# Two top-2 mixture-of-experts layers around a recurrent token-mixing attention layer

A Trainium2 kernel in raw Bass, and a series of changes to it. Each change is traced through the code, then its result is given.

For 16 sequences of 512 tokens the kernel runs a first expert layer, a recurrent attention layer with a decayed scan, and a second expert layer, each behind a normalisation. A Python plan simulates the five queues once, and each engine then emits its tasks in that planned order with explicit semaphore waits whose counts come from the same order. PE multiplies fp16 high and low halves into eight PSUM banks, ACT and DVE evacuate them, Pool handles scatters, gathers and small power operations, and SP issues loads and transposing fetches. Expert rows travel through DRAM: scattered by expert, fetched in quads of four 128-row blocks, multiplied, stored to `ys` and gathered back. Rings of SBUF slots and PSUM banks are reused only after waits on the previous owner's readers.

## The inputs

The reference program's inputs, by name, type and shape:

~~~text
L0_attn_x: float32 [16, 512, 256]
L0_attn_time_mix_k: float32 [1, 1, 256]
L0_attn_time_mix_v: float32 [1, 1, 256]
L0_attn_time_mix_r: float32 [1, 1, 256]
L0_attn_time_decay: float32 [16, 16]
L0_attn_time_first: float32 [16, 16]
L0_attn_Wk: float32 [256, 256]
L0_attn_Wv: float32 [256, 256]
L0_attn_Wr: float32 [256, 256]
L0_attn_Wo: float32 [256, 256]
L0_attn_ln_g: float32 [256]
L0_attn_ln_b: float32 [256]
L0_ffn_gate_weight: float32 [8, 256]
L0_ffn_w_gate: float32 [8, 128, 256]
L0_ffn_w_up: float32 [8, 128, 256]
L0_ffn_w_down: float32 [8, 256, 128]
L0_ffn_ws_gate: float32 [256, 256]
L0_ffn_ws_up: float32 [256, 256]
L0_ffn_ws_down: float32 [256, 256]
~~~

## The kernel

This version passes the check below. Parts that the changes do not touch are left out, as marked.

~~~python
from contextlib import ExitStack
import concourse.bass as bass
from concourse import mybir
F32 = mybir.dt.float32
F16 = mybir.dt.float16
U32 = mybir.dt.uint32
I32 = mybir.dt.int32
ALU = mybir.AluOpType
ACT = mybir.ActivationFunctionType
AX = mybir.AxisListType
P = 128
EPS = 1e-5
TOPK = 2
ROUTE_SCALE = 2.5
W_SCALE = 256.0
W_UNSCALE = 1.0 / W_SCALE
NSEQ, T, C = 16, 512, 256
NE, NSH = 8, 2
NCH = NSH + NE
KC, NT = C // P, T // P
GU = 2 * KC * P
CW = GU + C
SIZES = {"A": (2, 4, 5, 5), "B": (5, 5, 4, 2)}
assert all(sum(sizes) == NSEQ for sizes in SIZES.values())
GROUPS = {f: range(len(SIZES[f])) for f in SIZES}
MEMBERS = {(f, g): range(sum(SIZES[f][:g]), sum(SIZES[f][:g + 1])) for f in SIZES for g in GROUPS[f]}
MOST = max(max(sizes) for sizes in SIZES.values())
BLOCKS = {fg: len(m) * T * TOPK // P + NE for fg, m in MEMBERS.items()}
QUADS = {fg: n // 4 for fg, n in BLOCKS.items()}
assert all(n % 4 == 0 and n <= P for n in BLOCKS.values())
REGION = MOST * T + P
X_ROWS = NE * REGION + P
EARLY = 4
MIX_K, MIX_V, MIX_R, DECAY, FIRST, LN_G, LN_B = range(7)
N_ROWS, N_XT, N_XQ, N_Y, N_HID, N_XC = 3, 2, 3, 2, 2, 2
N_BANKS, N_OUT = 6, 2
HALVES = 2
GATE_0, UP_0, GATE_1, UP_1, DOWN = range(5)
SPLITS = ((0, NSH), (NSH, NSH + 4), (NSH + 4, NCH))
def group_of(f, s):
    return next(g for g in GROUPS[f] if s in MEMBERS[f, g])
def first_of(f, s):
    return MEMBERS[f, group_of(f, s)][0] == s
class Plan:
    WINDOW, FULL, BESIDE = 3.413, 0.75, 0.9
    RINGS = ("xt", "xq", "rows", "hid", "y")
    BEHIND = {"top2": "weights", "choose": "places", "route_exp": "weights"}
    def __init__(self):
        self.tasks, self.after, self.urgency, self.begun, self.not_before = {}, {}, {}, {}, {}
        self.slow, self.active, self.window, self.beside = True, 0.0, 0, 0.0
        self.engines = {e: [] for e in ("pe", "act", "dve", "pool", "sp")}
    def add(self, engine, name, key, us, urgency, after=(), lag=0.1, not_before=0.0):
        self.tasks[name, key] = engine, us, lag
        self.not_before[name, key] = not_before
        self.after[name, key] = [a for a in after if a is not None]
        self.urgency[name, key] = urgency
    def enter(self, window):
        while self.window < window:
            self.slow, self.active = self.active < self.FULL * self.WINDOW, 0.0
            self.window += 1
    def products(self, begin, us):
# ... lines 62 to 74 left out
    def run(self, takes, frees, follows):
# ... lines 76 to 95 left out
        while events:
# ... lines 97 to 109 left out
            for e in order:
# ... lines 111 to 157 left out
                self.begun[k] = now
                _, us, lag = self.tasks[k]
                if e == "pe":
                    us = self.products(now, us)
# ... lines 162 to 164 left out
                events.append((now + us, None))
                events.append((now + us + lag, k))
        missing = [k for k in self.tasks if k not in over]
        assert not missing, missing[:20]
        return order, has, had, turn, max(over.values())
def schedule():
    plan = Plan()
    add = plan.add
    PACE = 36.0
    FIRST_A = 15.8
    FIRST_T = 144.0
    A_LEAD = 265.4
    A_GAP = 28.5
    E_LEAD = 83.5
    B_LAG = 88.6
    EB_LAG = 29.5
    E_GAP = 4.9
    EB_GAP = 4.2
    G_LAG = 137.7
    t_at = {s: FIRST_T + PACE * s for s in range(NSEQ)}
    a_at = {s: FIRST_A + 11.0 * s if group_of("A", s) < 2 else
            t_at[MEMBERS["A", group_of("A", s)][0]] - A_LEAD + A_GAP * (s - MEMBERS["A", group_of("A", s)][0])
            for s in range(NSEQ)}
    b_at = {s: t_at[s] + B_LAG for s in range(NSEQ)}
    add("act", "w_hi", (0, 0), 0.3, -9, lag=14.0)
    add("dve", "w_lo", (0, 0), 0.3, -9, [("w_hi", (0, 0))])
    last_split = 0
    for i, at in ((1, 2.0), (2, 24.0), (3, 40.0)):
        add("act", "w_hi", (i, 0), 2.6, at, [("w_hi", (last_split, 0))])
        add("dve", "w_lo", (i, 0), 3.2, at, [("w_hi", (i, 0)), ("w_lo", (last_split, 0))])
        last_split = i
    add("act", "w_hi", (4, 0), 5.0, 60, [("w_hi", (3, 0))])
    add("dve", "w_lo", (4, 0), 5.2, 60, [("w_hi", (4, 0)), ("w_lo", (3, 0))])
    add("pe", "o_bias", (), 0.9, 62, [("w_hi", (4, 0))])
    add("act", "o_bias_out", (), 0.4, 63, [("o_bias", ())])
    add("dve", "o_scale", (), 0.7, 63, [("o_bias", ()), ("w_lo", (4, 0))])
# ... lines 201 to 203 left out
    add("dve", "w_lo", (5, 0), 0.7, 67, [("w_hi", (5, 0))])
    def back(name, s, *more):
        return (name, (s - 1, *more)) if s > 0 else None
    def moments(n, s, at, after):
        add("dve", "stats", (n, s), 2.1, at, after + [("rstd", (n, s - 1)) if s else None],
            not_before=at - 5 if n == "1" and group_of("A", s) >= 2 else 0.0)
        add("pool", "rstd", (n, s), 1.4, at + 2, [("stats", (n, s)), ("norm", (n, s - 1)) if s else None])
    def rows_of(f, s, n, at):
# ... lines 212 to 217 left out
        add("dve", "resid", (f, s), 1.32, at + 27, [("down", ("S", f, s, c)) for c in range(NSH)])
        add("pe", "router", (f, s), 0.6, at + 18, [("turn_rows", (f, s)), ("w_lo", (0, 0))])
        add("dve", "top2", (f, s), 1.55, at + 20, [("router", (f, s))])
        add("pool", "route_exp", (f, s), 1.7, at + 21, [("top2", (f, s))])
        add("dve", "choose", (f, s), 0.95, at + 22,
            [("top2", (f, s)), ("total", (f, group_of(f, s) - 1)) if s > 0 and first_of(f, s) else None])
        add("pe", "rank", (f, s), 0.4, at + 23, [("choose", (f, s))])
        add("dve", "weights", (f, s), 1.0, at + 25, [("route_exp", (f, s))])
        add("dve", "places", (f, s), 1.0, at + 24,
            [("rank", (f, s)), ("y_places", (f, group_of(f, s) - 1)) if s > 0 and first_of(f, s) else None])
        for j in range(NT):
            add("pool", "scatter", (f, s, j), 2.4, at + 26, [("places", (f, s))], lag=2.5)
    def chunk(what, f, a, b, at, after):
        key = (what, f, a, b)
        add("pe", "gate_up", key, 3.0 if what == "E" else 2.75, at, after)
        add("act", "silu", key, 0.6, at + 1.5, [("gate_up", key)])
        add("dve", "gated", key, 0.7, at + 2, [("silu", key)])
        add("act", "hidden_hi", key, 0.63, at + 3, [("gated", key)])
        add("dve", "hidden_lo", key, 0.72, at + 4, [("hidden_hi", key)])
        add("pe", "down", key, 1.45, at + 5, [("hidden_lo", key)])
    def experts(f, g, at, gap):
        rows = [(f, s) for s in MEMBERS[f, g]]
        add("pe", "total", (f, g), 0.1, at - 20, [("choose", rows[-1])])
        add("dve", "table", (f, g), 2.0, at - 19, [("total", (f, g))])
        add("pe", "table_turn", (f, g), 0.2, at - 18, [("table", (f, g))])
        add("dve", "table_out", (f, g), 0.2, at - 17, [("table_turn", (f, g))])
        add("dve", "y_places", (f, g), 1.6, at, [("table", (f, g)), ("places", rows[-1])])
        add("sp", "tails", (f, g), 5.2, at - 17, [("table", (f, g))], lag=2.0)
        scattered = [("scatter", (*fs, j)) for fs in rows for j in range(NT)]
        for q in range(QUADS[f, g]):
            add("sp", "fetch", (f, g, q), 5.7, at - 10 + gap * q,
                [("tails", (f, g)), ("table_out", (f, g))] + scattered, lag=1.8)
            key = ("E", f, g, q)
            chunk(*key, at + gap * q, [("fetch", (f, g, q)), ("w_lo", (3, 0))])
            add("act", "evac", key, 1.1, at + gap * q + 8, [("down", key)])
            add("act", "y_store", (f, g, q), 0.55, at + gap * q + 9, [("evac", key)], lag=3.6)
    def gathered(f, s, at):
        g = group_of(f, s)
        for h in range(HALVES):
            add("pool", "gather", (f, s, h), 4.9, at + h,
                [("y_store", (f, g, QUADS[f, g] - 1)), ("y_places", (f, g))], lag=2.0)
            add("dve", "combine", (f, s, h), 1.85, at + 8 + h, [("gather", (f, s, h)), ("resid", (f, s)),
                                                              ("weights", (f, s))])
    for s in range(NSEQ):
        at = a_at[s]
        if s < EARLY:
            add("sp", "load", (s,), 0.6, -20 + s, lag=4.0 + 3 * s)
        else:
            add("sp", "load", (s,), 0.6, at - 12, [("load", (s - 1,)), ("w_lo", (3, 0)) if s >= NSEQ // 2 else None],
                lag=4.0)
        moments("1", s, at, [("load", (s,))])
        rows_of("A", s, "1", at)
        at = t_at[s]
        gathered("A", s, at - 14)
        moments("2", s, at, [("combine", ("A", s, h)) for h in range(HALVES)])
        add("act", "norm", ("2", s), 2.1, at + 5, [("rstd", ("2", s)), ("bonus", (s - 1, KC - 1)) if s else None])
        add("pool", "bias", (s,), 2.5, at + 8, [("norm", ("2", s)), ("o_bias_out", ())])
        add("pe", "turn2", (s,), 1.05, at + 7, [("norm", ("2", s))])
        for m in range(KC):
            add("act", "turn_hi", (s, m), 0.6, at + 9 + m, [("turn2", (s,))] + ([("kv_proj", (s - N_XC, KC - 1))] if s >= N_XC else []))
            add("dve", "turn_lo", (s, m), 0.7, at + 10 + m, [("turn_hi", (s, m)), ("r_part", (s, m))])
        for m in range(KC):
            add("pe", "kv_proj", (s, m), 5.3, at + 13 + m,
                [("turn_lo", (s, k)) for k in range(KC)] + [("w_lo", (4, 0))]
                + ([("kv_proj", (s, m - 1))] if m else []))
            add("act", "k_copy", (s, m), 0.62, at + 20 + 2 * m,
                [("kv_proj", (s, m)), back("scan_turn", s), back("o_lo", s)])
            add("dve", "kv", (s, m), 0.7, at + 21 + 2 * m, [("k_copy", (s, m))])
            add("dve", "scan", (s, m), 1.22, at + 22 + 2 * m, [("kv", (s, m))])
            add("dve", "bonus", (s, m), 0.77, at + 23 + 2 * m, [("scan", (s, m))])
        for m in range(KC):
            add("act", "r_part", (s, m), 0.6, at + 9.5 + m, [("turn2", (s,)), ("turn_hi", (s, m)), back("receive", s)])
            add("dve", "r_mix", (s, m), 0.75, at + 14 + m, [("r_part", (s, m)), ("turn_lo", (s, m))])
            add("act", "mix_hi", (s, m), 0.6, at + 15 + m, [("r_mix", (s, m)), back("r_proj", s)])
            add("dve", "mix_lo", (s, m), 0.7, at + 16 + m, [("mix_hi", (s, m))])
        add("pe", "r_proj", (s,), 2.65, at + 21,
            [("kv_proj", (s, KC - 1))] + [("mix_lo", (s, m)) for m in range(KC)])
        for m in range(KC):
            add("act", "r_copy", (s, m), 0.62, at + 26, [("r_proj", (s,)), back("receive", s)])
        add("dve", "receive", (s,), 1.25, at + 28, [("bonus", (s, m)) for m in range(KC)]
            + [("r_copy", (s, m)) for m in range(KC)])
        add("pe", "scan_turn", (s,), 1.07, at + 30, [("receive", (s,))])
        add("act", "o_hi", (s,), 1.05, at + 30, [("receive", (s,)), back("out_proj", s)])
        add("dve", "o_lo", (s,), 1.3, at + 31, [("o_hi", (s,))])
        add("dve", "stats_o", (s,), 2.1, at + 32, [("scan_turn", (s,)), back("rstd_o", s)])
        add("pool", "rstd_o", (s,), 1.1, at + 34, [("stats_o", (s,)), back("out_resid", s)])
        add("pe", "out_proj", (s,), 2.7, at + 33, [("o_lo", (s,)), ("o_hi", (s,)), ("w_lo", (5, 0))])
        add("dve", "out_resid", (s,), 1.75, at + 37, [("rstd_o", (s,)), ("out_proj", (s,)), ("bias", (s,))])
# ... lines 306 to 332 left out
        def gone(taker, kind, b, count=1):
            done_of[taker, kind, b] = done_of.get((taker, kind, b), 0) + 1
            if done_of[taker, kind, b] == count:
                out.append((taker, kind, b))
# ... lines 337 to 387 left out
def program(nc, x, w_chunks, w_attn, w_router, channels, consts_in, xs, ys, out):
    order, has, had, streams, _ = schedule()
    nth = {}
    for tasks in order.values():
        seen = {}
        for name, key in tasks:
            seen[name] = nth[name, key] = seen.get(name, 0) + 1
    def val(name, *key, per=1, part=None):
        return (nth[name, key] - 1) * per + (per if part is None else part + 1)
    chunks = list(streams["chunks"])
# ... lines 398 to 404 left out
    with ExitStack() as ctx:
        def sb(name, shape, dt=F32):
            return ctx.enter_context(nc.sbuf_tensor(name, shape, dt))
        def sem(name):
            return ctx.enter_context(nc.semaphore(name))
        ps = ctx.enter_context(nc.psum_tensor("ps", [P, 8, 512], F32))
# ... lines 411 to 460 left out
        LNS = ("1", "2", "3", "o")
# ... lines 462 to 546 left out
        out_resid_done = sem("out_resid_done")
        def released(name, key, b):
            if name == "gate_up":
                return (silu_done, gated_done)[b], chunk_no[key] + 1
            if name == "down":
                if key[0] == "E":
                    return evac_done, val("evac", *key, per=2, part=b)
                return resid_done, val("resid", *key[1:3], per=2, part=b)
            if name == "turn2":
                return r_mixed, val("r_mix", *key, b)
            if name == "kv_proj":
                return (k_copied, kv_done)[b], val(("k_copy", "kv")[b], *key)
            if name == "r_proj":
                return r_copied, val("r_copy", *key, b)
            if name == "scan_turn":
                return stats_done["o"], val("stats_o", *key)
            if name == "out_proj":
                return out_resid_done, val("out_resid", *key, per=NT, part=2 * b + 1)
            if name == "router":
                return logits_out, val("top2", *key)
            if name == "rank":
                return place_done, val("places", *key)
            if name == "total":
                return table_step, val("table", *key, per=7, part=1)
            if name == "table_turn":
                return table_out, val("table_out", *key)
            return (bias_out, 1) if name == "o_bias" else (centered, 1)
        def uses(n, buf, of):
            return (n - buf + of - 1) // of
        def bank_of(name, key, b):
            return has[(name, key), "out" if name == "down" else "bank"][b] + (N_BANKS if name == "down" else 0)
        block = ctx.enter_context(nc.Block())
        @block.sync
        def _(sp):
            x_tok = x.rearrange("s (j p) c -> s p j c", p=P)
            out_tok = out.rearrange("s (j p) c -> s p j c", p=P)
            SP_ONLY = [mybir.EngineType.SP]
            def load(s):
                if s >= NSEQ // 2:
                    sp.wait_ge(w_split, 4)
                if s >= 4:
                    sp.wait_ge(x_in[s % 4], 16 * (s // 4))
                sp.dma_start(acc[:, s], x_tok[s]).then_inc(x_in[s % 4], 16)
            def turn_rows(f, s):
                n = row_no[f, s]
                sp.wait_ge(row_hi_done, val("row_hi", f, s))
                sp.wait_ge(row_lo_done, val("row_lo", f, s))
                if n >= N_XT:
                    old = row_sets[n - N_XT]
                    sp.wait_ge(up_done, chunk_no["S", *old, NSH - 1] + 1)
                    sp.wait_ge(router_done, val("router", *old))
                for j in range(NT):
                    sp.dma_start_transpose(xt[:, n % N_XT, :, j * P:(j + 1) * P],
                                           rows[:, n % N_ROWS, j, :]).then_inc(xt_in[n % N_XT], 16)
            def tails(f, g):
                sp.wait_ge(table_done, val("table", f, g))
                to = xs[f, g]
                at = nc.values_load_multi_w_load_instructions(
                    tail_at[0:1, :], engines=SP_ONLY, min_val=0, max_val=NE * REGION - P,
                    skip_runtime_bounds_check_because="counts are at most the group's tokens")[1]
                for e in range(NE):
                    sp.dma_start(to[bass.ds(at[e], P), :], zeros[:]).then_inc(tails_in, 16)
                sp.dma_start(to[NE * REGION:NE * REGION + P, :], zeros[:]).then_inc(tails_in, 16)
            def fetch(f, g, q):
                n = quad_no[f, g, q]
                if q == 0:
                    sp.wait_ge(table_out, val("table_out", f, g))
                    n_rows = row_no[f, MEMBERS[f, g][-1]] + 1
                    for b in range(N_ROWS):
                        sp.wait_ge(scattered[b], 16 * NT * TOPK * uses(n_rows, b, N_ROWS))
                    sp.wait_ge(tails_in, 16 * (NE + 1) * val("tails", f, g))
                at = nc.values_load_multi_w_load_instructions(
                    tab[f, g][0:1, 4 * q:4 * q + 4], engines=SP_ONLY, min_val=0, max_val=NE * REGION,
                    skip_runtime_bounds_check_because="the table is made of bounded counts")[1]
                if n >= N_XQ:
                    sp.wait_ge(up_done, chunk_no["E", *quads[n - N_XQ]] + 1)
                for i in range(4):
                    sp.dma_start_transpose(xq[:, n % N_XQ, :, i * P:(i + 1) * P],
                                           xs[f, g][bass.ds(at[i], P), :])\
                        .then_inc(xq_in[n % N_XQ], 16)
            def store(s):
                sp.wait_ge(combined, max(val("combine", "B", s, h) for h in range(HALVES)))
                sp.dma_start(out_tok[s], acc[:, s]).then_inc(stored, 16)
            do = {"load": load, "turn_rows": turn_rows, "tails": tails, "fetch": fetch, "store": store}
            tasks = order["sp"]
            load(0)
            sp.dma_start(r_stage[:], w_router).then_inc(router_in, 16)
            for i, (first, last) in enumerate(SPLITS):
                for c in range(first, last):
                    sp.dma_start(w_stage[:, c].rearrange("p u n -> p (u n)"), w_chunks[c]).then_inc(w_in[i], 16)
                if i + 1 < EARLY:
                    load(i + 1)
            sp.dma_start(a_stage, w_attn).then_inc(attn_in, 16)
            for name, key in tasks:
                if not (name == "load" and key[0] < EARLY):
                    do[name](*key)
            sp.wait_ge(stored, 16 * NSEQ)
        @block.gpsimd
        def _(pool):
# ... lines 646 to 666 left out
            def rstd_o(s):
                pool.wait_ge(var_done["o"], s + 1)
                if s > 0:
                    pool.wait_ge(out_resid_done, val("out_resid", s - 1, per=NT))
                g.tensor_tensor(rstd_t["o"][:], var_eps["o"][:], neg_half[:], ALU.pow)\
                    .then_inc(rstd_done["o"], 1)
            def route_exp(f, s):
                pool.wait_ge(max_done, val("top2", f, s))
                if row_no[f, s] > 0:
                    pool.wait_ge(weight_step, 4 * row_no[f, s] - 3)
                g.tensor_tensor(p_exp[:], inv_e[:], best[:, :, 0:TOPK], ALU.pow)\
                    .then_inc(exp_done, 1)
# ... lines 679 to 689 left out
            def gather(f, s, h):
# ... lines 691 to 693 left out
                for b in range(N_Y):
                    pool.wait_ge(y_stored[b], 16 * uses(n_quads, b, N_Y))
                if n > 0:
                    pool.wait_ge(combined, val("combine", *got_by[h][n - 1]))
# ... lines 698 to 705 left out
            def bias(s):
                pool.wait_ge(bias_out, 1)
                pool.wait_ge(norm_done["2"], s + 1)
                g.tensor_tensor(acc[:, s], acc[:, s],
                                o_bias[:].unsqueeze(1).to_broadcast([P, NT, C]), ALU.add)\
                    .then_inc(biased, 1)
# ... lines 712 to 716 left out
        def _(pe):
            expert_cols = {}
            def bank_free(name, key, b):
                old = had[(name, key), "out" if name == "down" else "bank"][b]
                if old:
                    (old_name, old_key), old_b = old
                    pe.wait_ge(*released(old_name, old_key, old_b))
                return bank_of(name, key, b)
            def gate_up(what, f, *which):
                key = (what, f, *which)
                if what == "S":
# ... lines 728 to 733 left out
                    for b, done in ((0, gate_done), (1, up_done)):
                        bank = bank_free("gate_up", key, b)
                        for k in range(KC):
                            hi, lo = xt[:, n % N_XT, k, :], xt[:, n % N_XT, KC + k, :]
                            nc.tensor.matmul(ps[:, bank, :], w_hi[2 * k + b][:, cols], hi, start=(k == 0), stop=False)
                            nc.tensor.matmul(ps[:, bank, :], w_hi[2 * k + b][:, cols], lo, start=False, stop=False)
                            mm = nc.tensor.matmul(ps[:, bank, :], w_lo[2 * k + b][:, cols], hi, start=False,
                                                  stop=(k == KC - 1))
                        mm.then_inc(done, 1)
                    return
                g, q = which
                n = quad_no[f, g, q]
                if q == 0:
                    pe.wait_ge(w_split, 4)
                    pe.wait_ge(table_out, val("table_out", f, g))
                first = nc.values_load_multi_w_load_instructions(
                    tab[f, g][1:2, 4 * q:4 * q + 4], engines=[mybir.EngineType.PE], min_val=NSH * P,
                    max_val=(NCH - 1) * P, skip_runtime_bounds_check_because="a count of at most seven")[1]
                for j in range(4):
                    for p in range(DOWN):
                        for w in (w_hi, w_lo):
                            nc.tensor.lower_ap(w[p][:, bass.ds(first[j], P)], for_matmul_weights=True)
                expert_cols[key] = first
                pe.wait_ge(xq_in[n % N_XQ], 64 * (n // N_XQ + 1))
                for b, done in ((0, gate_done), (1, up_done)):
                    bank = bank_free("gate_up", key, b)
                    for j in range(4):
                        half = ps[:, bank, j * P:(j + 1) * P]
                        cols = bass.ds(first[j], P)
                        for k in range(KC):
                            hi = xq[:, n % N_XQ, k, j * P:(j + 1) * P]
                            lo = xq[:, n % N_XQ, KC + k, j * P:(j + 1) * P]
                            nc.tensor.matmul(half, w_hi[2 * k + b][:, cols], hi, start=(j == 0 and k == 0),
                                             stop=False, skip_group_check=True)
                            nc.tensor.matmul(half, w_hi[2 * k + b][:, cols], lo, start=False, stop=False,
                                             skip_group_check=True)
                            mm = nc.tensor.matmul(half, w_lo[2 * k + b][:, cols], hi, start=False,
                                                  stop=(j == 3 and k == KC - 1), skip_group_check=True)
                    mm.then_inc(done, 1)
            def down(what, f, *which):
                key = (what, f, *which)
                i = chunk_no[key]
# ... lines 776 to 827 left out
            def total(f, g):
                bank = bank_free("total", (f, g), 0)
                last = MEMBERS[f, g][-1]
                pe.wait_ge(carry_done, val("choose", f, last))
                nc.tensor.matmul(ps[:, bank, 0:NE], ones[:], carry[f][:, (last + 1) % 2, :], start=True, stop=True)\
                    .then_inc(total_done, 1)
            def table_turn(f, g):
                bank, n = bank_free("table_turn", (f, g), 0), BLOCKS[f, g]
                pe.wait_ge(table_done, val("table", f, g))
                nc.tensor.transpose(ps[0:2, bank, 0:n], rows_of[0:n, :], ident[0:n, 0:n])\
                    .then_inc(table_turned, 1)
            def turn2(s):
                pe.wait_ge(norm_done["2"], s + 1)
                for m in range(KC):
                    bank = bank_free("turn2", (s,), m)
                    for j in range(NT):
                        mm = nc.tensor.transpose(ps[:, bank, j * P:(j + 1) * P],
                                                 norm2[:, j, m * P:(m + 1) * P], ident[:])
                    mm.then_inc(turned2, 1)
            def project(s, bank, which, m):
# ... lines 848 to 857 left out
                return mm
            def kv_proj(s, m):
                if m == 0 and s == 0:
                    pe.wait_ge(w_split, 5)
                pe.wait_ge(turn_hi_done, val("turn_hi", s, KC - 1))
                pe.wait_ge(turn_lo_done, val("turn_lo", s, KC - 1))
                for b, done in ((0, k_done), (1, v_done)):
                    bank = bank_free("kv_proj", (s, m), b)
                    project(s, bank, b, m).then_inc(done, 1)
            def r_proj(s):
                pe.wait_ge(mix_hi_done, val("mix_hi", s, KC - 1))
                pe.wait_ge(mix_lo_done, val("mix_lo", s, KC - 1))
# ... lines 870 to 905 left out
            def o_bias_mm():
                bank = bank_free("o_bias", (), 0)
                pe.wait_ge(attn_in, 16)
                pe.wait_ge(wide_done, 1)
                for k in range(KC):
                    mm = nc.tensor.matmul(ps[:, bank, 0:C], b_wide[:, k, :], a_stage[:, 3, k, :],
                                          start=(k == 0), stop=(k == KC - 1))
                mm.then_inc(bias_done, 1)
            def o_mean():
                bank = bank_free("o_mean", (), 0)
                pe.wait_ge(scaled_done, 1)
                for k in range(KC):
                    mm = nc.tensor.matmul(ps[:, bank, 0:C], ones32, a_stage[:, 3, k, :],
                                          start=(k == 0), stop=(k == KC - 1))
                mm.then_inc(mean_done, 1)
# ... lines 921 to 928 left out
        def _(act):
# ... lines 930 to 934 left out
            act.dma_start(block_no[:], consts_in["block_no"]).then_inc(consts_dma, 16)
            def split_hi(i, _):
                if i == 0:
                    act.wait_ge(router_in, 16)
                    nc.scalar.activation(r_both[:, :, 0, :], r_stage[:], ACT.Copy, scale=W_SCALE)\
                        .then_inc(w_hi_done, 1)
                elif i <= len(SPLITS):
                    first, last = SPLITS[i - 1]
                    act.wait_ge(w_in[i - 1], 16 * (last - first))
                    for p in range(DOWN):
                        nc.scalar.activation(w_hi[p][:, first * P:last * P].rearrange("p (c n) -> p c n", n=P),
# ... lines 946 to 960 left out
                else:
                    act.wait_ge(centered, 1)
                    nc.scalar.activation(ao_hi[:], a_stage[:, 3], ACT.Copy, scale=W_SCALE).then_inc(w_hi_done, 1)
            def silu(*key):
                i = chunk_no[key]
                act.wait_ge(gate_done, i + 1)
                if i >= N_HID:
                    act.wait_ge(lo_done, i + 1 - N_HID)
                nc.scalar.activation(hid[:, i % N_HID, :], ps[:, bank_of("gate_up", key, 0), :], ACT.Silu,
                                     scale=W_UNSCALE).then_inc(silu_done, 1)
            def hidden_hi(*key):
                i = chunk_no[key]
                act.wait_ge(gated_done, i + 1)
                if i >= N_HID:
                    act.wait_ge(down_done, i + 1 - N_HID)
                nc.scalar.copy(hid_h[:, i % N_HID, :], hid[:, i % N_HID, :]).then_inc(hi_done, 1)
            def evac(*key):
                n = quad_no[key[1:]]
                act.wait_ge(down_done, chunk_no[key] + 1)
                if n >= N_Y:
                    act.wait_ge(y_stored[n % N_Y], 16 * (n // N_Y))
                for b in range(2):
                    nc.scalar.copy(y_sb[:, n % N_Y, 2 * b:2 * b + 2, :].rearrange("p j c -> p (j c)"),
                                   ps[:, bank_of("down", key, b), :]).then_inc(evac_done, 1)
            def y_store(f, g, q):
                n = quad_no[f, g, q]
                act.wait_ge(evac_done, val("evac", "E", f, g, q, per=2))
                act.dma_start(ys[f, g][4 * q * P:4 * (q + 1) * P, :].rearrange("(j p) c -> p j c", p=P),
                             y_sb[:, n % N_Y]).then_inc(y_stored[n % N_Y], 16)
            def norm(n, s):
                act.wait_ge(rstd_done[n], s + 1)
                to = norm2 if n == "2" else norm32
                if n == "2" and s > 0:
                    act.wait_ge(bonus_done, val("bonus", s - 1, KC - 1))
                if n != "2" and row_no["A" if n == "1" else "B", s] > 0:
                    act.wait_ge(row_lo_done, row_no["A" if n == "1" else "B", s])
                for j in range(NT):
                    ins = nc.scalar.activation(to[:, j, :], acc[:, s, j, :], ACT.Identity,
                                               bias=shift_t[n][:, j:j + 1], scale=rstd_t[n][:, j:j + 1])
                ins.then_inc(norm_done[n], 1)
            def row_hi(f, s):
                n = row_no[f, s]
                act.wait_ge(norm_done["1" if f == "A" else "3"], s + 1)
                if n >= N_ROWS:
                    act.wait_ge(scattered[n % N_ROWS], 16 * NT * TOPK * (n // N_ROWS))
                nc.scalar.copy(rows[:, n % N_ROWS, :, 0:C], norm32[:]).then_inc(row_hi_done, 1)
            def turn_hi(s, m):
                act.wait_ge(turned2, 2 * s + m + 1)
                if s >= N_XC:
                    act.wait_ge(v_done, 2 * (s - N_XC + 1))
                nc.scalar.copy(xc_h[:, s % N_XC, m, :], ps[:, bank_of("turn2", (s,), m), :])\
                    .then_inc(turn_hi_done, 1)
            def r_part(s, m):
                act.wait_ge(turned2, 2 * s + m + 1)
                if s > 0:
                    act.wait_ge(received, s)
                nc.scalar.activation(r_sb[:, m, :], ps[:, bank_of("turn2", (s,), m), :], ACT.Copy,
                                     scale=chan[:, MIX_R, m:m + 1]).then_inc(r_parted, 1)
            def mix_hi(s, m):
                act.wait_ge(r_mixed, val("r_mix", s, m))
                if s > 0:
                    act.wait_ge(r_done, 2 * s)
                nc.scalar.copy(r_h[:, m, :], r_sb[:, m, :]).then_inc(mix_hi_done, 1)
            def k_copy(s, m):
                act.wait_ge(k_done, 2 * s + m + 1)
                if s > 0:
                    act.wait_ge(scan_turned, s)
                    act.wait_ge(o_lo_done, s)
                nc.scalar.activation(k_sb[:, m, :], ps[:, bank_of("kv_proj", (s, m), 0), :], ACT.Copy,
                                     scale=W_UNSCALE).then_inc(k_copied, 1)
            def r_copy(s, m):
                act.wait_ge(r_done, 2 * s + m + 1)
                act.wait_ge(mix_lo_done, val("mix_lo", s, KC - 1))
                nc.scalar.activation(r_sb[:, m, :], ps[:, bank_of("r_proj", (s,), m), :], ACT.Copy,
                                     scale=W_UNSCALE).then_inc(r_copied, 1)
            def o_hi(s):
                act.wait_ge(received, s + 1)
                if s > 0:
                    act.wait_ge(out_proj_done, 2 * s)
                nc.scalar.copy(oh[:], state[:]).then_inc(o_hi_done, 1)
            def o_bias_out():
                act.wait_ge(bias_done, 1)
                nc.scalar.copy(o_bias[:], ps[:, bank_of("o_bias", (), 0), 0:C]).then_inc(bias_out, 1)
            act.wait_ge(const_set, 7)
            nc.scalar.activation(p_one[:, 0, 0:1], neg_half[:, 0:1], ACT.Silu)
            act.wait_ge(chan_in, 16)
            do = {"w_hi": split_hi, "silu": silu, "hidden_hi": hidden_hi, "evac": evac, "y_store": y_store, "norm": norm,
                  "row_hi": row_hi, "turn_hi": turn_hi, "k_copy": k_copy, "r_copy": r_copy, "r_part": r_part,
                  "mix_hi": mix_hi, "o_hi": o_hi, "o_bias_out": o_bias_out}
            for name, key in order["act"]:
                do[name](*key)
        @block.vector
        def _(dve):
            v = nc.vector
            def split_lo(i, _):
                dve.wait_ge(w_hi_done, i + 1)
                def low(lo, full, hi):
                    return v.scalar_tensor_tensor(out=lo, in0=full, scalar=W_SCALE, in1=hi, op0=ALU.mult,
                                                  op1=ALU.subtract)
# ... lines 1060 to 1083 left out
            def gated(*key):
                i = chunk_no[key]
                dve.wait_ge(up_done, i + 1)
                dve.wait_ge(silu_done, i + 1)
                v.scalar_tensor_tensor(out=hid[:, i % N_HID, :], in0=ps[:, bank_of("gate_up", key, 1), :],
                                       scalar=W_UNSCALE, in1=hid[:, i % N_HID, :], op0=ALU.mult,
                                       op1=ALU.mult).then_inc(gated_done, 1)
            def hidden_lo(*key):
                i = chunk_no[key]
                dve.wait_ge(hi_done, i + 1)
                v.tensor_tensor(hid_l[:, i % N_HID, :], hid[:, i % N_HID, :], hid_h[:, i % N_HID, :], ALU.subtract)\
                    .then_inc(lo_done, 1)
            def resid(f, s):
                dve.wait_ge(down_done, chunk_no["S", f, s, NSH - 1] + 1)
                dve.wait_ge(norm_done["1" if f == "A" else "3"], s + 1)
                for b in range(2):
                    some = acc[:, s, 2 * b:2 * b + 2, :].rearrange("p j c -> p (j c)")
                    v.scalar_tensor_tensor(out=some, in0=ps[:, bank_of("down", ("S", f, s, 0), b), :],
                                           scalar=0.5 * W_UNSCALE, in1=some, op0=ALU.mult, op1=ALU.add)\
                        .then_inc(resid_done, 1)
            def combine(f, s, h):
                n = got_by[h].index((f, s, h))
                dve.wait_ge(y_in[h], 16 * 2 * TOPK * (n + 1))
                dve.wait_ge(resid_done, val("resid", f, s, per=2))
                dve.wait_ge(weights_done, val("weights", f, s))
                for k in range(TOPK):
# ... lines 1110 to 1116 left out
            def stats(n, s):
# ... lines 1118 to 1121 left out
                else:
                    dve.wait_ge(out_resid_done, val("out_resid", s, per=NT))
                if s > 0:
                    dve.wait_ge(moments_done[n], s)
# ... lines 1126 to 1155 left out
            def row_lo(f, s):
                n = row_no[f, s]
                dve.wait_ge(row_hi_done, val("row_hi", f, s))
                some = rows[:, n % N_ROWS]
                v.tensor_tensor(some[:, :, C:2 * C], norm32[:], some[:, :, 0:C], ALU.subtract)\
                    .then_inc(row_lo_done, 1)
# ... lines 1162 to 1281 left out
                dve.wait_ge(behind_step, 3 * n)
                v.tensor_tensor(y_pos[:, seqs[0]:seqs[-1] + 1].rearrange("p s j k -> p (s j k)"),
                                flat, summed, ALU.subtract).then_inc(y_placed, 1)
            def table_out_(f, g):
                dve.wait_ge(table_turned, val("table_turn", f, g))
                v.tensor_copy(tab[f, g][:], ps[0:2, bank_of("table_turn", (f, g), 0), 0:BLOCKS[f, g]])\
                    .then_inc(table_out, 1)
            def turn_lo(s, m):
                dve.wait_ge(turn_hi_done, val("turn_hi", s, m))
                dve.wait_ge(r_parted, val("r_part", s, m))
                if s >= N_XC:
                    dve.wait_ge(v_done, 2 * (s - N_XC + 1))
                v.tensor_tensor(xc_l[:, s % N_XC, m, :], ps[:, bank_of("turn2", (s,), m), :],
                                xc_h[:, s % N_XC, m, :], ALU.subtract).then_inc(turn_lo_done, 1)
            def r_mix(s, m):
                dve.wait_ge(r_parted, val("r_part", s, m))
                dve.wait_ge(turned2, 2 * s + m + 1)
                v.scalar_tensor_tensor(out=r_sb[:, m, 1:T], in0=ps[:, bank_of("turn2", (s,), m), 0:T - 1],
                                       scalar=less_mix[:, m:m + 1], in1=r_sb[:, m, 1:T], op0=ALU.mult,
                                       op1=ALU.add).then_inc(r_mixed, 1)
            def mix_lo(s, m):
                dve.wait_ge(mix_hi_done, val("mix_hi", s, m))
                if s > 0:
                    dve.wait_ge(r_done, 2 * s)
                v.tensor_tensor(r_l[:, m, :], r_sb[:, m, :], r_h[:, m, :], ALU.subtract).then_inc(mix_lo_done, 1)
            def kv(s, m):
                dve.wait_ge(k_copied, 2 * s + m + 1)
                dve.wait_ge(v_done, 2 * s + m + 1)
                dve.wait_ge(turned2, 2 * s + 2)
                v.scalar_tensor_tensor(out=kv_sb[:, m, :], in0=ps[:, bank_of("kv_proj", (s, m), 1), :],
                                       scalar=W_UNSCALE, in1=k_sb[:, m, :], op0=ALU.mult, op1=ALU.mult)\
                    .then_inc(kv_done, 1)
            def scan(s, m):
                dve.wait_ge(kv_done, 2 * s + m + 1)
                v.tensor_tensor_scan(state[:, m, :], decay[:, m:m + 1].to_broadcast([P, T]), kv_sb[:, m, :],
                                     0.0, ALU.mult, ALU.add).then_inc(scan_done, 1)
            def bonus(s, m):
                dve.wait_ge(scan_done, 2 * s + m + 1)
                v.scalar_tensor_tensor(out=state[:, m, :], in0=kv_sb[:, m, :], scalar=chan[:, FIRST, m:m + 1],
                                       in1=state[:, m, :], op0=ALU.mult, op1=ALU.add).then_inc(bonus_done, 1)
            def receive(s):
                dve.wait_ge(bonus_done, 2 * s + 2)
                dve.wait_ge(r_copied, 2 * s + 2)
                v.tensor_tensor(state[:], state[:], r_sb[:], ALU.mult).then_inc(received, 1)
            def o_lo(s):
                dve.wait_ge(o_hi_done, s + 1)
                if s > 0:
                    dve.wait_ge(out_proj_done, 2 * s)
                v.tensor_tensor(ol[:], state[:], oh[:], ALU.subtract).then_inc(o_lo_done, 1)
# ... lines 1331 to 1340 left out
            def o_scale():
                dve.wait_ge(bias_done, 1)
                for k in range(KC):
                    ins = v.tensor_scalar(a_stage[:, 3, k, :], a_stage[:, 3, k, :], chan[:, LN_G, k:k + 1],
                                          None, ALU.mult)
                ins.then_inc(scaled_done, 1)
            def o_center():
                dve.wait_ge(mean_done, 1)
                for k in range(KC):
                    ins = v.tensor_tensor(a_stage[:, 3, k, :], a_stage[:, 3, k, :],
                                          ps[:, bank_of("o_mean", (), 0), 0:C], ALU.subtract)
                ins.then_inc(centered, 1)
# ... lines 1353 to 1372 left out
def kernel(**inputs):
# ... lines 1374 to 1377 left out
    def lhs(w):
        return w.T.reshape(KC, P, -1).transpose(1, 0, 2)
# ... lines 1380 to 1396 left out
    constants = {"ident": np.eye(P, dtype=np.float32),
                 "earlier": np.triu(np.ones((P, P), np.float16), 1),
                 "experts": np.tile(experts, (P, 1)), "region": np.tile(experts * REGION, (P, 1)),
# ... lines 1400 to 1406 left out
    args = [nc.dram_tensor(k, v.shape, mybir.dt.from_np(v.dtype), kind="ExternalInput").ap()
            for k, v in arrays.items()]
    out = nc.dram_tensor("out_0_dram", a["L0_attn_x"].shape, F32, kind="ExternalOutput").ap()
    xs = {(f, g): nc.dram_tensor(f"xs{f}{g}", [X_ROWS, 2 * C], F16).ap() for f, g in BLOCKS}
    ys = {(f, g): nc.dram_tensor(f"ys{f}{g}", [n * P, C], F32).ap() for (f, g), n in BLOCKS.items()}
# ... lines 1412 to 1415 left out
~~~

## The check

Each version is built for the chip and then run in the instruction-level simulator with its race detector on. The run must end, and the outputs must be finite and agree with the reference within bounds. A version can fail by a data race (a PSUM bank conflict among them), a semaphore race, a deadlock, NaN or inf, wrong values, a read of memory that it has not written, or a refusal by the build. The simulator fills memory that was never written with NaN and refuses most reads of bytes that still belong to an earlier tile.

## Change 1, to the kernel above

~~~diff
--- before.py
+++ after.py
@@ -171,16 +171,16 @@
     plan = Plan()
     add = plan.add
     PACE = 36.0
-    FIRST_A = 15.8
-    FIRST_T = 144.0
-    A_LEAD = 265.4
-    A_GAP = 28.5
-    E_LEAD = 83.5
-    B_LAG = 88.6
-    EB_LAG = 29.5
-    E_GAP = 4.9
-    EB_GAP = 4.2
-    G_LAG = 137.7
+    FIRST_A = 17.1
+    FIRST_T = 114.3
+    A_LEAD = 223.9
+    A_GAP = 35.3
+    E_LEAD = 62.0
+    B_LAG = 82.0
+    EB_LAG = 14.6
+    E_GAP = 6.6
+    EB_GAP = 4.0
+    G_LAG = 93.4
     t_at = {s: FIRST_T + PACE * s for s in range(NSEQ)}
     a_at = {s: FIRST_A + 11.0 * s if group_of("A", s) < 2 else
             t_at[MEMBERS["A", group_of("A", s)][0]] - A_LEAD + A_GAP * (s - MEMBERS["A", group_of("A", s)][0])
@@ -250,7 +250,7 @@
             key = ("E", f, g, q)
             chunk(*key, at + gap * q, [("fetch", (f, g, q)), ("w_lo", (3, 0))])
             add("act", "evac", key, 1.1, at + gap * q + 8, [("down", key)])
-            add("act", "y_store", (f, g, q), 0.55, at + gap * q + 9, [("evac", key)], lag=3.6)
+            add("sp", "y_store", (f, g, q), 0.6, at + gap * q + 9, [("evac", key)], lag=3.6)
     def gathered(f, s, at):
         g = group_of(f, s)
         for h in range(HALVES):
@@ -553,7 +553,7 @@
                     return evac_done, val("evac", *key, per=2, part=b)
                 return resid_done, val("resid", *key[1:3], per=2, part=b)
             if name == "turn2":
-                return r_mixed, val("r_mix", *key, b)
+                return turn_lo_done, val("turn_lo", *key, b)
             if name == "kv_proj":
                 return (k_copied, kv_done)[b], val(("k_copy", "kv")[b], *key)
             if name == "r_proj":
@@ -624,10 +624,16 @@
                     sp.dma_start_transpose(xq[:, n % N_XQ, :, i * P:(i + 1) * P],
                                            xs[f, g][bass.ds(at[i], P), :])\
                         .then_inc(xq_in[n % N_XQ], 16)
+            def y_store(f, g, q):
+                n = quad_no[f, g, q]
+                sp.wait_ge(evac_done, val("evac", "E", f, g, q, per=2))
+                sp.dma_start(ys[f, g][4 * q * P:4 * (q + 1) * P, :].rearrange("(j p) c -> p j c", p=P),
+                             y_sb[:, n % N_Y]).then_inc(y_stored[n % N_Y], 16)
             def store(s):
                 sp.wait_ge(combined, max(val("combine", "B", s, h) for h in range(HALVES)))
                 sp.dma_start(out_tok[s], acc[:, s]).then_inc(stored, 16)
-            do = {"load": load, "turn_rows": turn_rows, "tails": tails, "fetch": fetch, "store": store}
+            do = {"load": load, "turn_rows": turn_rows, "tails": tails, "fetch": fetch,
+                  "y_store": y_store, "store": store}
             tasks = order["sp"]
             load(0)
             sp.dma_start(r_stage[:], w_router).then_inc(router_in, 16)
@@ -749,11 +755,11 @@
                 first = nc.values_load_multi_w_load_instructions(
                     tab[f, g][1:2, 4 * q:4 * q + 4], engines=[mybir.EngineType.PE], min_val=NSH * P,
                     max_val=(NCH - 1) * P, skip_runtime_bounds_check_because="a count of at most seven")[1]
+                expert_cols[key] = first
                 for j in range(4):
                     for p in range(DOWN):
                         for w in (w_hi, w_lo):
                             nc.tensor.lower_ap(w[p][:, bass.ds(first[j], P)], for_matmul_weights=True)
-                expert_cols[key] = first
                 pe.wait_ge(xq_in[n % N_XQ], 64 * (n // N_XQ + 1))
                 for b, done in ((0, gate_done), (1, up_done)):
                     bank = bank_free("gate_up", key, b)
@@ -982,11 +988,6 @@
                 for b in range(2):
                     nc.scalar.copy(y_sb[:, n % N_Y, 2 * b:2 * b + 2, :].rearrange("p j c -> p (j c)"),
                                    ps[:, bank_of("down", key, b), :]).then_inc(evac_done, 1)
-            def y_store(f, g, q):
-                n = quad_no[f, g, q]
-                act.wait_ge(evac_done, val("evac", "E", f, g, q, per=2))
-                act.dma_start(ys[f, g][4 * q * P:4 * (q + 1) * P, :].rearrange("(j p) c -> p j c", p=P),
-                             y_sb[:, n % N_Y]).then_inc(y_stored[n % N_Y], 16)
             def norm(n, s):
                 act.wait_ge(rstd_done[n], s + 1)
                 to = norm2 if n == "2" else norm32
@@ -1044,7 +1045,7 @@
             act.wait_ge(const_set, 7)
             nc.scalar.activation(p_one[:, 0, 0:1], neg_half[:, 0:1], ACT.Silu)
             act.wait_ge(chan_in, 16)
-            do = {"w_hi": split_hi, "silu": silu, "hidden_hi": hidden_hi, "evac": evac, "y_store": y_store, "norm": norm,
+            do = {"w_hi": split_hi, "silu": silu, "hidden_hi": hidden_hi, "evac": evac, "norm": norm,
                   "row_hi": row_hi, "turn_hi": turn_hi, "k_copy": k_copy, "r_copy": r_copy, "r_part": r_part,
                   "mix_hi": mix_hi, "o_hi": o_hi, "o_bias_out": o_bias_out}
             for name, key in order["act"]:
~~~

The change retunes the schedule constants, moves `y_store` from the ACT queue to SP, releases the `turn2` bank on `turn_lo_done` rather than `r_mixed`, and records `expert_cols[key]` earlier. Two things are to be checked: whether every read of the `turn2` bank is complete once `turn_lo_done` reaches its count, and whether SP's in-order queue can reach every `y_store` and `fetch` without a circular wait.

Four tasks read a `turn2` bank: `turn_hi` and `r_part` on ACT, `turn_lo` and `r_mix` on DVE. `r_mix` reads `in0=ps[:, bank_of("turn2", (s,), m), 0:T - 1]`. Its planned dependencies include `("turn_lo", (s, m))`, and its urgency is `at + 14 + m` against `at + 10 + m`, so `turn_lo_done` counts up before `r_mix` reads. For sequence 1, m = 0, the new release is `turn_lo_done` at 3.

Take `kv_proj` of sequence 1 as the next owner. It waits for `turn_lo_done` at 4, for `turn_hi_done`, and for that 3 in `bank_free`. None covers `r_mix`. `r_proj` does wait behind `r_mix`, through `mix_hi_done`, but it is planned after `kv_proj`. PE therefore writes the bank while DVE may still read it, which the Trainium skill (PSUM — Partial Sum Buffer) lists as a collision on one bank and quadrant.

On SP, `y_store` awaits `evac_done`, whose planned chain leads back to the same quad's `fetch`, already ahead of it. No circle starts there; the unordered bank access is a data race.

Verdict: it fails with a data race.

Result: the version failed with a data race.

~~~text
PsumBankConflict: PSUM bank conflict (core 0): PE WRITE(ps) and the earlier DVE READ(ps) both use PSUM bank 5, partitions 0-31, and nothing orders them: the earlier instruction is DVE instruction #476 and engine PE is only synchronized with DVE instructions through #471. Two engines may not access one 2048-byte PSUM bank within the same 32-partition quadrant at the same time, reads included and whether or not their bytes overlap (here partitions 0-127 on DVE and 0-127 on PE): the bank is one single-ported RAM per partition and the hardware does not arbitrate. On trn2 the NEFF runs to completion and NRT reports TRAINIUM_NC_ERROR_TYPE_PSUM_COLLISION (NRT_EXEC_COMPLETED_WITH_ERR, code 1004), a colliding read can return corrupted data and a colliding Activation or DVE write is mostly dropped; measured for every pairing of a PE write, an Activation read or write and a DVE read or write in one block, clean across quadrants and across banks. Order the two with a semaphore wait, or put them on different banks. (neuron-cc's scheduler fences such pairs, in a pass concourse does not run; Tile serializes the accesses to each PSUM bank.)
[cut]
~~~

## Change 2, to the kernel above

This one passes the check and is taken as given; a later change starts from it.

~~~diff
--- before.py
+++ after.py
@@ -624,10 +624,16 @@
                     sp.dma_start_transpose(xq[:, n % N_XQ, :, i * P:(i + 1) * P],
                                            xs[f, g][bass.ds(at[i], P), :])\
                         .then_inc(xq_in[n % N_XQ], 16)
+            def y_store(f, g, q):
+                n = quad_no[f, g, q]
+                sp.wait_ge(evac_done, val("evac", "E", f, g, q, per=2))
+                sp.dma_start(ys[f, g][4 * q * P:4 * (q + 1) * P, :].rearrange("(j p) c -> p j c", p=P),
+                             y_sb[:, n % N_Y]).then_inc(y_stored[n % N_Y], 16)
             def store(s):
                 sp.wait_ge(combined, max(val("combine", "B", s, h) for h in range(HALVES)))
                 sp.dma_start(out_tok[s], acc[:, s]).then_inc(stored, 16)
-            do = {"load": load, "turn_rows": turn_rows, "tails": tails, "fetch": fetch, "store": store}
+            do = {"load": load, "turn_rows": turn_rows, "tails": tails, "fetch": fetch,
+                  "y_store": y_store, "store": store}
             tasks = order["sp"]
             load(0)
             sp.dma_start(r_stage[:], w_router).then_inc(router_in, 16)
@@ -749,6 +755,7 @@
                 first = nc.values_load_multi_w_load_instructions(
                     tab[f, g][1:2, 4 * q:4 * q + 4], engines=[mybir.EngineType.PE], min_val=NSH * P,
                     max_val=(NCH - 1) * P, skip_runtime_bounds_check_because="a count of at most seven")[1]
+                expert_cols[key] = first
                 for j in range(4):
                     for p in range(DOWN):
                         for w in (w_hi, w_lo):
~~~

## Change 3, on top of change 2

~~~diff
--- before.py
+++ after.py
@@ -171,16 +171,16 @@
     plan = Plan()
     add = plan.add
     PACE = 36.0
-    FIRST_A = 15.8
-    FIRST_T = 144.0
-    A_LEAD = 265.4
-    A_GAP = 28.5
-    E_LEAD = 83.5
-    B_LAG = 88.6
-    EB_LAG = 29.5
-    E_GAP = 4.9
-    EB_GAP = 4.2
-    G_LAG = 137.7
+    FIRST_A = 17.1
+    FIRST_T = 114.3
+    A_LEAD = 223.9
+    A_GAP = 35.3
+    E_LEAD = 62.0
+    B_LAG = 82.0
+    EB_LAG = 14.6
+    E_GAP = 6.6
+    EB_GAP = 4.0
+    G_LAG = 93.4
     t_at = {s: FIRST_T + PACE * s for s in range(NSEQ)}
     a_at = {s: FIRST_A + 11.0 * s if group_of("A", s) < 2 else
             t_at[MEMBERS["A", group_of("A", s)][0]] - A_LEAD + A_GAP * (s - MEMBERS["A", group_of("A", s)][0])
@@ -250,7 +250,7 @@
             key = ("E", f, g, q)
             chunk(*key, at + gap * q, [("fetch", (f, g, q)), ("w_lo", (3, 0))])
             add("act", "evac", key, 1.1, at + gap * q + 8, [("down", key)])
-            add("act", "y_store", (f, g, q), 0.55, at + gap * q + 9, [("evac", key)], lag=3.6)
+            add("sp", "y_store", (f, g, q), 0.6, at + gap * q + 9, [("evac", key)], lag=3.6)
     def gathered(f, s, at):
         g = group_of(f, s)
         for h in range(HALVES):
@@ -755,7 +755,6 @@
                 first = nc.values_load_multi_w_load_instructions(
                     tab[f, g][1:2, 4 * q:4 * q + 4], engines=[mybir.EngineType.PE], min_val=NSH * P,
                     max_val=(NCH - 1) * P, skip_runtime_bounds_check_because="a count of at most seven")[1]
-                expert_cols[key] = first
                 for j in range(4):
                     for p in range(DOWN):
                         for w in (w_hi, w_lo):
@@ -989,11 +988,6 @@
                 for b in range(2):
                     nc.scalar.copy(y_sb[:, n % N_Y, 2 * b:2 * b + 2, :].rearrange("p j c -> p (j c)"),
                                    ps[:, bank_of("down", key, b), :]).then_inc(evac_done, 1)
-            def y_store(f, g, q):
-                n = quad_no[f, g, q]
-                act.wait_ge(evac_done, val("evac", "E", f, g, q, per=2))
-                act.dma_start(ys[f, g][4 * q * P:4 * (q + 1) * P, :].rearrange("(j p) c -> p j c", p=P),
-                             y_sb[:, n % N_Y]).then_inc(y_stored[n % N_Y], 16)
             def norm(n, s):
                 act.wait_ge(rstd_done[n], s + 1)
                 to = norm2 if n == "2" else norm32
@@ -1051,7 +1045,7 @@
             act.wait_ge(const_set, 7)
             nc.scalar.activation(p_one[:, 0, 0:1], neg_half[:, 0:1], ACT.Silu)
             act.wait_ge(chan_in, 16)
-            do = {"w_hi": split_hi, "silu": silu, "hidden_hi": hidden_hi, "evac": evac, "y_store": y_store, "norm": norm,
+            do = {"w_hi": split_hi, "silu": silu, "hidden_hi": hidden_hi, "evac": evac, "norm": norm,
                   "row_hi": row_hi, "turn_hi": turn_hi, "k_copy": k_copy, "r_copy": r_copy, "r_part": r_part,
                   "mix_hi": mix_hi, "o_hi": o_hi, "o_bias_out": o_bias_out}
             for name, key in order["act"]:
~~~

The change retunes the schedule constants, schedules `y_store` on SP, deletes the ACT version, and drops the earlier of two `expert_cols[key]` assignments. Two things are to be checked: whether SP's in-order queue of `fetch` and `y_store` can always advance given the waits on `evac_done` and `up_done`, and whether the `y_stored` counts that `evac` and `gather` await still cover the stores they need.

`y_store` on SP waits on `evac_done`, and its plan entry lists `("evac", key)`. Behind that, `chunk` lists `down`, the hidden steps, `gate_up` and the same quad's `fetch`, so a store stands behind its own fetch. `fetch` n waits on `up_done` from quad n − 3 (`N_XQ` is 3) and `evac` n on store n − 2 (`N_Y` is 2); `RINGS` names both buffers to the plan. Queues follow the begin times of one plan, so these waits point to work begun earlier and no circle closes. In the printed lines the new constants enter only as urgencies and `not_before`; `val` recounts from the resulting order.

Each store adds 16 to `y_stored[n % N_Y]` once, now from SP's `do` alone. `evac` 5 awaits 32 on slot 1, from stores 1 and 3. Store n follows `evac` n, which followed store n − 2, so one store per semaphore is in flight and a full count means landed data. `gather` awaits `16 * uses(n_quads, b, N_Y)`: for seven quads, 64 and 48, four stores and three. The remaining `expert_cols[key]` assignment keeps the same `first`.

Verdict: it passes the check.

Result: the version passed the check.

## Change 4, on top of change 3

~~~diff
--- before.py
+++ after.py
@@ -275,7 +275,7 @@
         add("pe", "turn2", (s,), 1.05, at + 7, [("norm", ("2", s))])
         for m in range(KC):
             add("act", "turn_hi", (s, m), 0.6, at + 9 + m, [("turn2", (s,))] + ([("kv_proj", (s - N_XC, KC - 1))] if s >= N_XC else []))
-            add("dve", "turn_lo", (s, m), 0.7, at + 10 + m, [("turn_hi", (s, m)), ("r_part", (s, m))])
+            add("dve", "turn_lo", (s, m), 0.7, at + 10 + m, [("turn_hi", (s, m))])
         for m in range(KC):
             add("pe", "kv_proj", (s, m), 5.3, at + 13 + m,
                 [("turn_lo", (s, k)) for k in range(KC)] + [("w_lo", (4, 0))]
@@ -286,7 +286,7 @@
             add("dve", "scan", (s, m), 1.22, at + 22 + 2 * m, [("kv", (s, m))])
             add("dve", "bonus", (s, m), 0.77, at + 23 + 2 * m, [("scan", (s, m))])
         for m in range(KC):
-            add("act", "r_part", (s, m), 0.6, at + 9.5 + m, [("turn2", (s,)), ("turn_hi", (s, m)), back("receive", s)])
+            add("act", "r_part", (s, m), 0.6, at + 11 + m, [("turn2", (s,)), back("receive", s)])
             add("dve", "r_mix", (s, m), 0.75, at + 14 + m, [("r_part", (s, m)), ("turn_lo", (s, m))])
             add("act", "mix_hi", (s, m), 0.6, at + 15 + m, [("r_mix", (s, m)), back("r_proj", s)])
             add("dve", "mix_lo", (s, m), 0.7, at + 16 + m, [("mix_hi", (s, m))])
@@ -1289,7 +1289,6 @@
                     .then_inc(table_out, 1)
             def turn_lo(s, m):
                 dve.wait_ge(turn_hi_done, val("turn_hi", s, m))
-                dve.wait_ge(r_parted, val("r_part", s, m))
                 if s >= N_XC:
                     dve.wait_ge(v_done, 2 * (s - N_XC + 1))
                 v.tensor_tensor(xc_l[:, s % N_XC, m, :], ps[:, bank_of("turn2", (s,), m), :],
~~~

The change removes the ordering of `turn_lo` after `r_part` from both the plan and the emitted `r_parted` wait, drops `turn_hi` from the planned dependencies of `r_part`, and gives `r_part` a later urgency. Two things are to be checked: whether `r_part` on ACT and `turn_lo` on DVE never access one `turn2` bank unordered, and whether `r_mixed` still follows every read of that bank.

`r_part` on ACT and `turn_lo` on DVE both read `ps[:, bank_of("turn2", (s,), m), :]`. `turn_lo` now waits on `turn_hi_done` and, from sequence 2, on `v_done`. `r_part` waits on `turned2` and, from sequence 1, on `received`. At sequence 0, m = 0, those are `turn_hi_done` at 1 and `turned2` at 1. `back("receive", 0)` is None, so `turn2` alone makes `turn_hi` and `r_part` ready. Urgencies `at + 9 + m` and `at + 11 + m` put `r_part` after `turn_hi` on ACT. The increment that starts `turn_lo` therefore comes before `r_part` has read, and nothing orders the two reads of one bank.

The Trainium skill (PSUM — Partial Sum Buffer) counts a ScalarE read against a VectorE read on one bank and quadrant as a collision, with wrong data returned.

`r_mix` still waits on `r_parted` and is planned behind `turn_lo` on DVE's strict FIFO queue, and `turn_lo` itself waited on `turn_hi_done`. `r_mixed` thus follows all four readers and PE's reuse stays guarded. The two reads before it race.

Verdict: it fails with a data race.

Result: the version failed with a data race.

~~~text
PsumBankConflict: PSUM bank conflict (core 0): DVE READ(ps) and the earlier Activation READ(ps) both use PSUM bank 5, partitions 0-31, and nothing orders them: the earlier instruction is Activation instruction #138 and engine DVE is only synchronized with Activation instructions through #136. Two engines may not access one 2048-byte PSUM bank within the same 32-partition quadrant at the same time, reads included and whether or not their bytes overlap (here partitions 0-127 on Activation and 0-127 on DVE): the bank is one single-ported RAM per partition and the hardware does not arbitrate. On trn2 the NEFF runs to completion and NRT reports TRAINIUM_NC_ERROR_TYPE_PSUM_COLLISION (NRT_EXEC_COMPLETED_WITH_ERR, code 1004), a colliding read can return corrupted data and a colliding Activation or DVE write is mostly dropped; measured for every pairing of a PE write, an Activation read or write and a DVE read or write in one block, clean across quadrants and across banks. Order the two with a semaphore wait, or put them on different banks. (neuron-cc's scheduler fences such pairs, in a pass concourse does not run; Tile serializes the accesses to each PSUM bank.)
[cut]
~~~
